# A change to a kernel

A Trainium2 kernel in raw Bass. Each change is traced through the code before it is run; then its result is given, and at the end why.

## The inputs

The reference program's inputs, by name, type and shape:

~~~text
x: float32 [16, 128, 128]
ctx_2048: float32 [16, 128, 256]
itok_Bx1_68_817: int32 [16, 1]
mask_BxS2_if0: int32 [16, 128]
mask_BxS2_fk1: float32 [16, 128]
g_xattn: float32 [4]
g_ffn: float32 [4]
L0_xattn_b: float32 [128]
L0_ffn_Wg: float32 [8, 128]
L0_ffn_bg: float32 [8]
L0_ffn_W1: float32 [8, 512, 128]
L0_ffn_b1: float32 [8, 512]
L0_ffn_W3: float32 [8, 512, 128]
L0_ffn_b3: float32 [8, 512]
L0_ffn_W2: float32 [8, 128, 512]
L0_ffn_b2: float32 [8, 128]
L1_xattn_W_in: float32 [128, 128]
L1_xattn_b_in: float32 [128]
L1_xattn_g_res: float32 [128]
L1_xattn_g_init: float32 [256]
L1_ffn_w1_w: float32 [512, 128]
L1_ffn_w1_s: float32 [512]
L1_ffn_w2_w: float32 [512, 128]
L1_ffn_w2_s: float32 [512]
L1_ffn_h1_w: float32 [512, 512]
L1_ffn_h1_s: float32 [512]
L1_ffn_h2_w: float32 [512, 512]
L1_ffn_h2_s: float32 [512]
L1_ffn_w3_w: float32 [128, 512]
L1_ffn_w3_s: float32 [128]
L2_xattn_W_src: float32 [256, 256]
L2_xattn_b_src: float32 [256]
L2_xattn_W_tgt: float32 [128, 128]
L2_xattn_b_tgt: float32 [128]
L2_xattn_W_out: float32 [128, 256]
L2_xattn_b_out: float32 [128]
L2_ffn_Wg: float32 [128, 8]
L2_ffn_bg: float32 [8]
L2_ffn_W1: float32 [8, 128, 512]
L2_ffn_b1: float32 [8, 512]
L2_ffn_W2: float32 [8, 512, 128]
L2_ffn_b2: float32 [8, 128]
L2_ffn_gamma: float32 [128]
L2_ffn_beta: float32 [128]
L3_xattn_w_qkv: float32 [384, 128]
L3_xattn_w_proj: float32 [128, 128]
L3_xattn_b_proj: float32 [128]
L3_ffn_router_w: float32 [128, 8]
L3_ffn_router_b: float32 [8]
L3_ffn_we_gate: float32 [8, 128, 128]
L3_ffn_we_up: float32 [8, 128, 128]
L3_ffn_we_down: float32 [8, 128, 128]
~~~

## The kernel

This version passes the check below. Parts that the changes do not touch are left out, as marked.

~~~python
from contextlib import ExitStack
import numpy as np
import concourse.bass as bass
from concourse import mybir
F32 = mybir.dt.float32
F32R = mybir.dt.float32r
I32 = mybir.dt.int32
U32 = mybir.dt.uint32
ALU = mybir.AluOpType
ACT = mybir.ActivationFunctionType
AX = mybir.AxisListType
NBAT = 16
# ... lines 13 to 52 left out
class Names:
    OWN = [f"{n}{i}" for n in ("xg", "ga", "ys") for i in range(4)]
# ... lines 55 to 69 left out
class Kernel:
    def __init__(self, nc, ctx, A, out):
        self.nc, self.ctx, self.A, self.out = nc, ctx, A, out
        self.sig = Names(nc, ctx)
# ... lines 74 to 79 left out
        sb = self.sb
        self.X = sb(ctx, "X", [128, NBAT, 128])
        self.CTX = sb(ctx, "CTX", [128, NBAT, 256])
        self.DEP = sb(ctx, "DEP", [128, NBAT, 128])
# ... lines 84 to 103 left out
    def sb(self, stack, name, shape, dt=F32):
        return stack.enter_context(self.nc.sbuf_tensor(name, shape, dt))
# ... lines 106 to 114 left out
    def ws(self, hi, n, a=0, b=None):
        s, e = WSP[n]
        return (self.WSh if hi else self.WSl)[:, s + a:(s + b if b is not None else e)]
    def wt(self, n, a=0, b=None):
        s, e = WSP[n]
        return self.WS[:, s + a:(s + b if b is not None else e)]
# ... lines 121 to 150 left out
        nc, A, sig = self.nc, self.A, self.sig
# ... lines 152 to 169 left out
        dve, st = self.nc.vector, self.ST[:, slot, :]
# ... lines 171 to 200 left out
    def __init__(self, K, st, tag, HD, NB, NV, extra=0):
        self.K, self.HD, self.NB, self.NV = K, HD, NB, NV
# ... lines 203 to 208 left out
        sb = K.sb
# ... lines 210 to 222 left out
        K = self.K
# ... lines 224 to 226 left out
        pool, K, HD, po = self.K.nc.gpsimd, self.K, self.HD, self.K.po
# ... lines 228 to 233 left out
        act, K, HD, n = self.K.nc.scalar, self.K, self.HD, self.NV * self.WO // 128
# ... lines 235 to 268 left out
        sp, sig = self.K.nc.sync, self.K.sig
# ... lines 270 to 286 left out
        pe, sig = self.K.nc.tensor, self.K.sig
# ... lines 288 to 290 left out
        pe, sig, K = self.K.nc.tensor, self.K.sig, self.K
# ... lines 292 to 336 left out
        pe, sig, NB = self.K.nc.tensor, self.K.sig, self.NB
# ... lines 338 to 347 left out
        pe, sig = self.K.nc.tensor, self.K.sig
# ... lines 349 to 351 left out
        act, sig = self.K.nc.scalar, self.K.sig
# ... lines 353 to 357 left out
        act, sig = self.K.nc.scalar, self.K.sig
# ... lines 359 to 364 left out
        act, sig = self.K.nc.scalar, self.K.sig
# ... lines 366 to 370 left out
        dve, sig, src = self.K.nc.vector, self.K.sig, self.K.SA[:, :]
# ... lines 372 to 385 left out
        dve, sig, dv, NH, HD = self.K.nc.vector, self.K.sig, self.K.dv, self.NH, self.HD
        o3 = self.rows(T[:, 0:self.WO])
        on = self.ON[:, b % 2, :]
# ... lines 389 to 393 left out
                          rc.to_broadcast([128, NH, HD]), ALU.mult).then_inc(sig("on").sem, 1)
# ... lines 395 to 398 left out
        pe, sig = self.K.nc.tensor, self.K.sig
# ... lines 400 to 406 left out
        pe, sig = self.K.nc.tensor, self.K.sig
# ... lines 408 to 413 left out
        pe, sig = self.K.nc.tensor, self.K.sig
# ... lines 415 to 417 left out
class Attn0:
    LAST = NBAT + 3
    def __init__(self, K, st, early):
        self.K, self.early = K, early
# ... lines 422 to 434 left out
        K = self.K
# ... lines 436 to 448 left out
        K, sig, sp = self.K, self.K.sig, self.K.nc.sync
# ... lines 450 to 456 left out
        K, sig, sp = self.K, self.K.sig, self.K.nc.sync
# ... lines 458 to 462 left out
        K, H, sig, sp = self.K, self.H, self.K.sig, self.K.nc.sync
# ... lines 464 to 500 left out
        K, H, sig, pe = self.K, self.H, self.K.sig, self.K.nc.tensor
# ... lines 502 to 552 left out
        K, H, sig, act = self.K, self.H, self.K.sig, self.K.nc.scalar
# ... lines 554 to 580 left out
        K, sig, dve, dv = self.K, self.K.sig, self.K.nc.vector, self.K.dv
# ... lines 582 to 590 left out
        K, H, sig, dve, dv = self.K, self.H, self.K.sig, self.K.nc.vector, self.K.dv
# ... lines 592 to 632 left out
        K, sig, dve, dv, SQ = self.K, self.K.sig, self.K.nc.vector, self.K.dv, self.K.SQ
# ... lines 634 to 640 left out
        K, sig, pool, po = self.K, self.K.sig, self.K.nc.gpsimd, self.K.po
# ... lines 642 to 658 left out
        K, sig, dve, dv = self.K, self.K.sig, self.K.nc.vector, self.K.dv
        st, rs = K.ST[:, 4, :], K.RS[:, 4, :]
# ... lines 661 to 673 left out
        K, sig, dve, dv = self.K, self.K.sig, self.K.nc.vector, self.K.dv
        st, rs = K.ST[:, 4, :], K.RS[:, 4, :]
# ... lines 676 to 687 left out
    def dve_depool_read(self, g, part, T):
        K, sig, dve = self.K, self.K.sig, self.K.nc.vector
# ... lines 690 to 692 left out
        elif part == 2:
            dve.wait_ge(*sig("dep_sum")(g + 1))
            dve.tensor_tensor(K.DEP[:, 4 * g:4 * g + 4, :], T.rearrange("p (b d) -> p b d", b=4),
                              K.br("bin").unsqueeze(1).to_broadcast([128, 4, 128]), ALU.add).then_inc(sig("dep").sem, 1)
    def dve_depool(self, g, part):
        K, sig, dve, dv = self.K, self.K.sig, self.K.nc.vector, self.K.dv
# ... lines 699 to 720 left out
        K, sig, pool = self.K, self.K.sig, self.K.nc.gpsimd
# ... lines 722 to 727 left out
        K, H, sig, pool = self.K, self.H, self.K.sig, self.K.nc.gpsimd
# ... lines 729 to 753 left out
        self.K, self.XB, self.banks = K, XB, banks
    def dve_normal(self, g, n, slot):
        K = self.K
# ... lines 757 to 760 left out
        K, pe = self.K, self.K.nc.tensor
# ... lines 762 to 764 left out
        K, act = self.K, self.K.nc.scalar
# ... lines 766 to 768 left out
        K, dve, c = self.K, self.K.nc.vector, slice(512 * g, 512 * g + 512)
        dve.wait_ge(*K.sig("xt_hi")(n))
        dve.tensor_tensor(K.XTl[:, c], T, K.XTh[:, c].bitcast(F32), ALU.subtract).then_inc(K.sig("xt_lo").sem, 1)
class Early:
    def __init__(self, K, st, tag, raw0, src, WN, parts, behind, bank):
        self.K, self.raw0, self.src, self.WN, self.parts = K, raw0, src, WN, parts
# ... lines 775 to 786 left out
        K, dve, dv, st = self.K, self.K.nc.vector, self.K.dv, self.K.ST[:, 5 + g, :]
# ... lines 788 to 794 left out
        K, pool, po = self.K, self.K.nc.gpsimd, self.K.po
# ... lines 796 to 804 left out
        K, act = self.K, self.K.nc.scalar
# ... lines 806 to 811 left out
        K, pe = self.K, self.K.nc.tensor
# ... lines 813 to 815 left out
        K, act = self.K, self.K.nc.scalar
# ... lines 817 to 819 left out
        K, dve, c = self.K, self.K.nc.vector, slice(512 * g, 512 * g + 512)
        dve.wait_ge(*K.sig("xt_hi")(g + 1))
        dve.tensor_tensor(K.XTl[:, c], T, K.XTh[:, c].bitcast(F32), ALU.subtract).then_inc(K.sig("xt_lo").sem, 1)
    def pe(self, s, freed):
        g = self.turn_at.get(s)
        if g is not None:
# ... lines 826 to 834 left out
        K, dve = self.K, self.K.nc.vector
# ... lines 836 to 848 left out
        K, pool = self.K, self.K.nc.gpsimd
# ... lines 850 to 856 left out
class Router:
    TILES = 23
    def __init__(self, K, st, tag, raw0, wname, bname, gate, tgcol, behind, bank, chunks):
        self.K, self.tag, self.raw0, self.gate, self.tgcol, self.behind = K, tag, raw0, gate, tgcol, behind
        self.wname, self.bname, self.chunks = wname, bname, chunks
        self.T = K.PS[bank][:, :]
        sb = K.sb
# ... lines 864 to 890 left out
    def counts(self):
        return {"r_consts": 1, "f_stats": 4, "f_rsqrt": 4, "xn": 4, "xn_turned": 4, "r_xt": 4, "logits": 4,
                "logits_read": 4, "w_diff": 2, "w_pow": 2, "sums": 2, "ranked": 2, "rank_read": 2, "pos": 2,
# ... lines 894 to 898 left out
        K, act = self.K, self.K.nc.scalar
# ... lines 900 to 904 left out
        K = self.K
# ... lines 906 to 908 left out
    def sp(self, s):
        K, sp, sig = self.K, self.K.nc.sync, self.K.sig
# ... lines 911 to 914 left out
        if g is not None:
            self.sp_normal(g)
    def sp_normal(self, g):
        K, sp, sig = self.K, self.K.nc.sync, self.K.sig
# ... lines 919 to 926 left out
    def pe(self, s, freed):
        g = self.turns(s)
        if g is not None:
            freed = self.pe_turn(g, freed)
        g = self.phase(s, 3)
        if g is not None and g < 2:
# ... lines 933 to 942 left out
        K, pe, sig = self.K, self.K.nc.tensor, self.K.sig
# ... lines 944 to 949 left out
        K, pe, sig = self.K, self.K.nc.tensor, self.K.sig
# ... lines 951 to 960 left out
    def pe_rank(self, h, freed):
        K, pe, sig = self.K, self.K.nc.tensor, self.K.sig
        for r in freed:
            pe.wait_ge(*r)
        pe.wait_ge(*sig("sums")(h + 1))
# ... lines 966 to 972 left out
        K, pe, sig, n = self.K, self.K.nc.tensor, self.K.sig, 2 * h + j + 1
# ... lines 974 to 984 left out
        K, pe, sig, T, sel = self.K, self.K.nc.tensor, self.K.sig, self.T, self.SEL[0:64, h, 0:self.TILES]
# ... lines 986 to 993 left out
    def act(self, s):
        g = self.phase(s, 1)
        if g is not None:
            self.act_normal(g)
        g = self.turns(s)
        if g is not None:
# ... lines 1000 to 1003 left out
        K, act, sig = self.K, self.K.nc.scalar, self.K.sig
# ... lines 1005 to 1013 left out
        K, act, sig = self.K, self.K.nc.scalar, self.K.sig
# ... lines 1015 to 1024 left out
        K, sig, dve = self.K, self.K.sig, self.K.nc.vector
# ... lines 1026 to 1029 left out
        sig, dve, op = self.K.sig, self.K.nc.vector, self.dve_small
# ... lines 1031 to 1045 left out
    def dve_second(self, h):
        sig, dve, op, rm, b = self.K.sig, self.K.nc.vector, self.dve_small, self.RM, slice(8 * h, 8 * h + 8)
# ... lines 1048 to 1054 left out
        dve.tensor_reduce(self.OREP[:, :].rearrange("p (e i) -> p e i", e=E8),
                          o.rearrange("p b e -> p e b").unsqueeze(2).to_broadcast([128, E8, 8, 8]), AX.X,
                          ALU.add).then_inc(sig("sums").sem, 1)
    def dve_weights(self, h):
        K, sig, dve, op = self.K, self.K.sig, self.K.nc.vector, self.dve_small
# ... lines 1060 to 1063 left out
        if self.tgcol is None:
# ... lines 1065 to 1071 left out
        K, sig, dve, op = self.K, self.K.sig, self.K.nc.vector, self.dve_small
# ... lines 1073 to 1088 left out
        K, sig, dve, n = self.K, self.K.sig, self.K.nc.vector, 2 * h + j
# ... lines 1090 to 1097 left out
        K, sig, dve, n = self.K, self.K.sig, self.K.nc.vector, 2 * h + j + 1
# ... lines 1099 to 1110 left out
        K, sig, dve, T, n = self.K, self.K.sig, self.K.nc.vector, self.T, self.TILES
# ... lines 1112 to 1117 left out
        K, dve, sig, dv = self.K, self.K.nc.vector, self.K.sig, self.K.dv
        st = K.ST[:, 5 + g, :]
# ... lines 1120 to 1126 left out
    def dve(self, s):
        g = self.phase(s, 0)
        if g is not None:
            self.dve_stats(g)
        g = self.phase(s, 3)
        if g is not None and g < 2:
# ... lines 1133 to 1149 left out
        K, pool, sig = self.K, self.K.nc.gpsimd, self.K.sig
# ... lines 1151 to 1156 left out
    def pool(self, s):
        K, pool, po, sig = self.K, self.K.nc.gpsimd, self.K.po, self.K.sig
# ... lines 1159 to 1161 left out
        if g is not None:
# ... lines 1163 to 1178 left out
        K, pool, sig = self.K, self.K.nc.gpsimd, self.K.sig
# ... lines 1180 to 1182 left out
        K, pool, sig, n = self.K, self.K.nc.gpsimd, self.K.sig, 2 * h + j
# ... lines 1184 to 1196 left out
        K = self.K
# ... lines 1198 to 1203 left out
class Router2(Router):
    homes = 4
    def normal_home(self, st):
        return self.K.DEP[:, :, :].rearrange("p (g b) d -> p g (b d)", g=4)
    def weights(self, st):
        K = self.K
# ... lines 1210 to 1388 left out
class Routed:
    HALF = Router.TILES
    NT = 2 * Router.TILES
    def __init__(self, K, st, router, bank, target):
# ... lines 1393 to 1403 left out
        self.sums = Sums(K, self.BRAW[:, 0:1024].rearrange("p (b j d) -> p b j d", b=4, j=2), 0, 8, target)
        K.ys = self.ys = [K.nc.dram_tensor(f"ys{tag}{h}", (self.HALF * 128, 128), F32, kind="Internal").ap() for h in range(2)]
    def counts(self):
        n = self.NT
        return self.R.counts() | self.sums.counts() | {
# ... lines 1409 to 1431 left out
    def sum_of(self, t):
        b = t - self.HALF - 6
        return b // 2 if b >= 0 and b % 2 == 0 and b // 2 < 8 else None
# ... lines 1435 to 1468 left out
    def pool(self):
        for t in range(3):
            self.pool_gather(t)
        for t in range(self.NT):
# ... lines 1473 to 1476 left out
            b = self.sum_of(t)
            if b is not None:
# ... lines 1479 to 1482 left out
                self.sums.pool(b)
# ... lines 1484 to 1592 left out
    def dve(self):
# ... lines 1594 to 1596 left out
        for i in range(self.NT + 3):
# ... lines 1598 to 1614 left out
            b = self.sum_of(i - 3)
            if b is not None:
                self.sums.dve(b)
# ... lines 1618 to 1653 left out
class Routed0(Routed):
    NB = 1152
    def __init__(self, K, st, router):
        super().__init__(K, st, router, 5, lambda b: K.X[:, b, :])
# ... lines 1658 to 1665 left out
    def sum_of(self, t):
        k = t - self.HALF - 5
        return k if 0 <= k < 4 else k // 2 + 2 if 4 < k < 13 and k % 2 == 1 else None
# ... lines 1669 to 1704 left out
    def counts(self):
        n = self.NT
        return super().counts() | Lead.counts() | {"h2": n, "tt": n, "st": n, "w2_hi": 8, "w2_lo": 6, "w2_lo_p": 2} | {"w2_in": 16}
# ... lines 1708 to 1710 left out
        K, sig = self.K, self.K.sig
        K.nc.sync.wait_ge(*sig("bi")(1))
        K.nc.sync.dma_start(self.BRAW[:, 0:1024].rearrange("p (e k) -> p e k", e=2),
                            K.A["w0"][:, 4:6, 1024:1536]).then_inc(sig("w2_in").sem, 16)
        K.sp_raw(self.raw2 + 2, K.A["w0"][:, 6:8, 1024:1536], 1024)
    def second_weights(self, c):
        a = slice(512 * (c % 2), 512 * (c % 2) + 512)
        src = self.BRAW[:, a] if c in (4, 5) else self.K.raw(self.raw2 + min(c // 2, 2))[:, a]
        src = src.rearrange("p (k d) -> p k d", k=4)
        return self.W2[:, c, :, 0:128], self.W2[:, c, :, 128:256], src
    def act_more(self, a, b):
        K, act, sig = self.K, self.K.nc.scalar, self.K.sig
        for c in range(a, b):
            hi, _, src = self.second_weights(c)
            if c in (0, 2, 6):
                act.wait_ge(*K.raw_ready(self.raw2 + min(c // 2, 2)))
            elif c == 4:
                act.wait_ge(*sig("w2_in")(16))
            act.copy(hi, src).then_inc(sig("w2_hi").sem, 1)
    def pool_more(self, t):
        K, pool, sig = self.K, self.K.nc.gpsimd, self.K.sig
        for c in (6, 7) if t == 1 else ():
            hi, lo, src = self.second_weights(c)
            pool.wait_ge(*sig("w2_hi")(c + 1))
            pool.tensor_tensor(lo, src, hi.bitcast(F32), ALU.subtract).then_inc(sig("w2_lo_p").sem, 1)
    def dve_more(self, a, b):
        K, dve, sig = self.K, self.K.nc.vector, self.K.sig
        for c in range(a, b):
            hi, lo, src = self.second_weights(c)
            dve.wait_ge(*sig("w2_hi")(c + 1))
            dve.tensor_tensor(lo, src, hi.bitcast(F32), ALU.subtract).then_inc(sig("w2_lo").sem, 1)
    def pe_first(self, t, v):
        K, pe, sig = self.K, self.K.nc.tensor, self.K.sig
        if t >= 2:
            pe.wait_ge(*sig("sg")(t - 1))
        self.pe_product(t, v, K.PS[t % 2], 0, 512, 0).then_inc(sig("h1").sem, 1)
        if t >= 2:
            pe.wait_ge(*sig("tt")(t - 1))
        self.pe_product(t, v, K.PS[2 + t % 2], 512, 512, 512).then_inc(sig("h2").sem, 1)
    def act_first(self, t):
        K, act, sig = self.K, self.K.nc.scalar, self.K.sig
        act.wait_ge(*sig("h1")(t + 1))
        if t >= 2:
            act.wait_ge(*sig("tt")(t - 1))
        act.activation(self.SG[:, t % 2, :], K.PS[t % 2], ACT.Silu).then_inc(sig("sg").sem, 1)
    def act_units(self, t):
        pass
    def dve_first(self, t):
        K, dve, sig = self.K, self.K.nc.vector, self.K.sig
        dve.wait_ge(*sig("h2")(t + 1))
        dve.wait_ge(*sig("sg")(t + 1))
        if t >= 2:
            dve.wait_ge(*sig("t_turned")(t - 1))
        dve.tensor_tensor(self.TT[:, t % 2, :], K.PS[2 + t % 2], self.SG[:, t % 2, :], ALU.mult).then_inc(sig("tt").sem, 1)
    def pe_units(self, t):
        K, pe, sig = self.K, self.K.nc.tensor, self.K.sig
        pe.wait_ge(*sig("tt")(t + 1))
        if t >= 1:
            pe.wait_ge(*sig("st")(t))
        K.turn4(pe, K.PS[4], self.TT[:, t % 2, :]).then_inc(sig("t_turned").sem, 1)
    def dve_units(self, t):
        K, dve, sig = self.K, self.K.nc.vector, self.K.sig
        dve.wait_ge(*sig("t_turned")(t + 1))
        if t >= 2:
            dve.wait_ge(*sig("second")(t - 1))
        dve.tensor_scalar(self.ST[:, t % 2, :], K.PS[4][:, :], 1.0, None, ALU.is_gt).then_inc(sig("st").sem, 1)
    def pe_second(self, t, v):
        K, pe, sig = self.K, self.K.nc.tensor, self.K.sig
        y = self.ybank(t)
        if t == 0:
            pe.wait_ge(*sig("w2_lo")(6))
            pe.wait_ge(*sig("w2_lo_p")(2))
        if t >= 1:
            pe.wait_ge(*sig("y")(t))
        pe.wait_ge(*sig("st")(t + 1))
        for k in range(4):
            pe.matmul(y, self.ST[:, t % 2, 128 * k:128 * k + 128],
                      self.W2[:, bass.DynSlice(v, 1), k, :].rearrange("p o d -> p (o d)"), start=(k == 0), stop=False)
        pe.matmul(y[:, 0:128], self.ONE[:, t % 4, :], self.BI[:, 1024:1152], start=False, stop=True).then_inc(sig("second").sem, 1)
class Routed2(Routed):
# ... lines 1791 to 1800 stand in the diff
        K, pe, sig = self.K, self.K.nc.tensor, self.K.sig
        if t >= 2:
            pe.wait_ge(*sig("sg")(t - 1))
        self.pe_product(t, v, K.PS[t % 2], 0, 512, 0).then_inc(sig("h1").sem, 1)
    def act_first(self, t):
        K, act, sig = self.K, self.K.nc.scalar, self.K.sig
        act.wait_ge(*sig("h1")(t + 1))
        if t >= 2:
            act.wait_ge(*sig("t_turned")(t - 1))
        act.activation(self.SG[:, t % 2, :], K.PS[t % 2], ACT.Gelu).then_inc(sig("sg").sem, 1)
    def dve_first(self, t):
        pass
    def pe_units(self, t):
        K, pe, sig = self.K, self.K.nc.tensor, self.K.sig
        pe.wait_ge(*sig("sg")(t + 1))
        if t >= 2:
            pe.wait_ge(*sig("sl")(t - 1))
        K.turn4(pe, K.PS[4 + t % 2], self.SG[:, t % 2, :]).then_inc(sig("t_turned").sem, 1)
    def act_units(self, t):
        K, act, sig = self.K, self.K.nc.scalar, self.K.sig
        act.wait_ge(*sig("t_turned")(t + 1))
        if t >= 2:
            act.wait_ge(*sig("second")(t - 1))
        act.copy(self.SH[:, t % 2, :], K.PS[4 + t % 2][:, :]).then_inc(sig("sh").sem, 1)
    def dve_units(self, t):
        K, dve, sig = self.K, self.K.nc.vector, self.K.sig
        dve.wait_ge(*sig("sh")(t + 1))
        dve.tensor_tensor(self.SL[:, t % 2, :], K.PS[4 + t % 2][:, :], self.SH[:, t % 2, :].bitcast(F32), ALU.subtract).then_inc(sig("sl").sem, 1)
    def pe_second(self, t, v):
        K, pe, sig = self.K, self.K.nc.tensor, self.K.sig
        y = self.ybank(t)
        if t >= 1:
            pe.wait_ge(*sig("y")(t))
        pe.wait_ge(*sig("sl")(t + 1))
        for k in range(4):
            w = self.R.W2[:, bass.DynSlice(v, 1), k, :].rearrange("p o d -> p (o d)")
            c = slice(128 * k, 128 * k + 128)
            pe.matmul(y, self.SH[:, t % 2, c], w, start=(k == 0), stop=False)
            pe.matmul(y[:, 0:128], self.SL[:, t % 2, c], self.R.W2[:, bass.DynSlice(v, 1), k, 0:128].rearrange("p o d -> p (o d)"),
                      start=False, stop=False)
        pe.matmul(y[:, 0:128], self.ONE[:, t % 4, :], self.BI[:, 512:640], start=False, stop=True).then_inc(sig("second").sem, 1)
class Experts3(Experts):
    TGCOL = 7
    two_banks = False
    LOGITS, LTURN, ROUTE, WEIGHTS = 4, 5, 5, 12
    order = list(range(32))
    early, late = 7, {8: 7}
    def __init__(self, K, st, early):
        super().__init__(K, st, early, "3", "Wr3", "rb3", False, 1, 3, 8)
        self.SG = K.sb(st, "SG3", [128, 3, 512])
        self.TC = K.DEP[:, :, :].rearrange("p (n b) d -> p n (b d)", n=4)
        self.WD = K.sb(st, "WD3", [128, E8, 128])
        self.HID = K.sb(st, "HID3", [128, NBAT, 512])
    def counts(self):
        n = len(self.seq)
        return super().counts() | {"h2": n, "prod": n, "tc": n, "fin": 4, "wd": 16}
    def w_freed(self, e):
        return self.K.sig("h2")(4 * (e + 1))
    def cbs_freed(self, n):
        return self.K.sig("tc")(n + 1)
    def turned(self, g):
        return self.K.PS[4 + g][:, :]
    def ybank(self, g):
        return self.K.PS[4 + g][:, :]
    def bank1(self, i):
        return self.K.PS[(2 * i) % 4][:, :]
    def bank2(self, i):
        return self.K.PS[(2 * i + 1) % 4][:, :]
    def hidden(self, i):
        return self.HID[:, i % NBAT, :]
    @staticmethod
    def weighed(i):
        return max(0, min(2 * (i - 12), i + 1, 32))
    @staticmethod
    def summed(i):
        return max(0, min(2 * (i - 13), i - 2, 32))
    def split_of(self, i):
        return {0: 1, 2: 2, 5: 3, 9: 4, 13: 5, 17: 6, 21: 7}.get(i)
    def sp(self):
        K, sig = self.K, self.K.sig
        K.nc.sync.dma_start(self.WD[:, :, :], K.A["w3"][:, :, 256:384]).then_inc(sig("wd").sem, 16)
        super().sp()
    def pe(self):
        K, sig, pe = self.K, self.K.sig, self.K.nc.tensor
        N = len(self.seq)
        for i in range(N + 3):
# ... lines 1887 to 1908 left out
            for j in range(self.summed(i - 1), self.summed(i)):
                self.pe_second(j)
        for g in range(NGRP):
            pe.wait_ge(*sig("fin")(g + 1))
            if g == 0:
                pe.wait_ge(*sig("sg")(N))
                pe.wait_ge(*sig("prod")(N))
            K.turn4(pe, K.PS[g][:, :], self.acc(g)).then_inc(sig("f_turned").sem, 1)
    def pe_second(self, j):
        K, sig, pe = self.K, self.K.sig, self.K.nc.tensor
        e, g, k = self.seq[j]
        if j == 0:
            pe.wait_ge(*sig("wd")(16))
            pe.wait_ge(*sig("logits_read")(1))
            pe.wait_ge(*sig("ctt")(1))
        pe.wait_ge(*sig("tc")(j + 1))
        pe.matmul(self.ybank(g), self.WD[:, e, :], self.TC[:, j % 4, :], start=(e == 0),
                  stop=(e == E8 - 1)).then_inc(sig("second").sem, 1)
    def act(self):
        K, sig, act = self.K, self.K.sig, self.K.nc.scalar
        N = len(self.seq)
        for i in range(N):
            act.wait_ge(*sig("h1")(i + 1))
            if i >= 3:
                act.wait_ge(*sig("prod")(i - 2))
            act.activation(self.SG[:, i % 3, :], self.bank1(i), ACT.Silu).then_inc(sig("sg").sem, 1)
            if i == 0:
                self.early_part.act_normal(3)
            if i == 1:
                self.early_part.act_hi(3, self.turned(3))
            if i == self.LOGITS:
                for h in range(NGRP):
                    self.act_logits(h, self.turned(h))
            if i == self.WEIGHTS:
                self.act_weights(K.PS[6][:, :])
        for g in range(NGRP):
            act.wait_ge(*sig("second")(N - 3 + g))
            act.copy(self.acc(g), self.ybank(g)).then_inc(sig("fin").sem, 1)
    def dve(self):
        K, sig, dve = self.K, self.K.sig, self.K.nc.vector
        self.early_part.dve_stats(3)
        N = len(self.seq)
        for i in range(N):
            dve.wait_ge(*sig("h2")(i + 1))
            dve.wait_ge(*sig("sg")(i + 1))
            if i >= NBAT:
                dve.wait_ge(*sig("tc")(i - NBAT + 1))
            dve.tensor_tensor(self.hidden(i), self.bank2(i), self.SG[:, i % 3, :], ALU.mult).then_inc(sig("prod").sem, 1)
            if i == 1:
                self.early_part.dve_lo(3, self.turned(3))
            f = self.split_of(i)
            if f:
                self.dve_lo_part(f, 0, 1)
            if self.ROUTE <= i < self.ROUTE + 6:
                for r in range(3):
                    self.dve_route(3 * (i - self.ROUTE) + r, K.PS[5][:, :])
            for j in range(self.weighed(i - 1), self.weighed(i)):
                dve.wait_ge(*self.cbs_ready(j))
                dve.wait_ge(*sig("prod")(j + 1))
                if j >= 4:
                    dve.wait_ge(*sig("second")(j - 3))
                dve.tensor_tensor(self.TC[:, j % 4, :], self.hidden(j), self.cb(j), ALU.mult).then_inc(sig("tc").sem, 1)
        for g in range(NGRP):
            self.dve_finish(g, K.PS[g][:, :])
    def pool(self):
        K, pool = self.K, self.K.nc.gpsimd
        self.early_part.pool_rsqrt(3)
        for i in range(len(self.seq)):
            f = self.split_of(i)
            if f:
                self.hi_part(f, 0, 1, pool).then_inc(K.sig("w_hi").sem, 1)
            if i == self.ROUTE + 3:
                self.pool_power()
    def sp_out(self):
        K, sp, sig = self.K, self.K.nc.sync, self.K.sig
        for g in range(NGRP):
            sp.wait_ge(*sig("f_read")(g + 1))
            sp.dma_start(K.out[:, 4 * g:4 * g + 4, :], K.X[:, 4 * g:4 * g + 4, :]).then_inc(sig(f"out{g}").sem, 16)
        for g in range(NGRP):
            sp.wait_ge(*sig(f"out{g}")(16))
class Sums:
    def __init__(self, K, home, first, n, target):
# ... lines 1991 to 1997 stand in the diff
            for r in K.results:
                pool.wait_ge(*r)
        if k >= self.homes:
            pool.wait_ge(*sig("summed")(k - self.homes + 1))
        for j in range(2):
            pool.indirect_dma_start(self.GA[:, k % self.homes, j, :], None, K.ys[b // 8],
                                    bass.IndirectOffsetOnAxis(ap=K.PI[:, j, b:b + 1], axis=0)).then_inc(sig(f"ga{k % 4}").sem, 16)
    def dve(self, b):
        K, dve, sig, dv, k = self.K, self.K.nc.vector, self.K.sig, self.K.dv, b - self.first
        x = self.target(b)
        dve.wait_ge(*sig(f"ga{k % 4}")(32 * (k // 4 + 1)))
        dve.scalar_tensor_tensor(out=x, in0=self.GA[:, k % self.homes, 0, :], scalar=K.W[:, 0, b:b + 1], in1=x, op0=ALU.mult,
                                 op1=ALU.add).then_inc(*dv.up())
        dve.wait_ge(*dv.now())
        dve.scalar_tensor_tensor(out=x, in0=self.GA[:, k % self.homes, 1, :], scalar=K.W[:, 1, b:b + 1], in1=x, op0=ALU.mult,
                                 op1=ALU.add).then_inc(sig("summed").sem, 1)
class Lead:
    def __init__(self, K, st):
        self.K = K
        flat = K.CTX[:, :, :].rearrange("p b d -> p (b d)")
        self.XB, self.LP = (flat[:, 512 * i:512 * i + 512] for i in range(2))
        self.XH, self.XL = (K.sb(st, f"LD{n}", [128, 512], F32R)[:, :] for n in "HL")
        self.T = K.PS[5][:, :]
    @staticmethod
    def counts():
        return {"l_stats": 2, "l_rsqrt": 2, "l_xn": 2, "l_turned": 2, "l_hi": 2, "l_lo": 2, "l_win": 1, "l_read": 1}
    def dve_stats(self, n, slot):
        K, dve, dv, st = self.K, self.K.nc.vector, self.K.dv, self.K.ST[:, slot, :]
        for i in range(4):
            dve.bn_stats(st[:, 8 + 6 * i:14 + 6 * i], K.X[:, i, :]).then_inc(*dv.up())
        for i in range(4):
            dve.wait_ge(dv.sem, dv.n - 3 + i)
            ins = dve.bn_aggr(st[:, 2 * i:2 * i + 2], st[:, 8 + 6 * i:14 + 6 * i])
        ins.then_inc(K.sig("l_stats").sem, 1)
    def pool_rsqrt(self, n, slot, rms):
        K, pool, po = self.K, self.K.nc.gpsimd, self.K.po
        rs, mv = K.RS[:, slot, :], K.ST[:, slot, 0:8].rearrange("p (b c) -> p b c", c=2)
        mul, add = (1.0 + LN_EPS, LN_EPS * LN_EPS) if rms else (1.0, LN_EPS)
        pool.wait_ge(*K.sig("l_stats")(n))
        pool.tensor_scalar(rs[:, 4:8], mv[:, :, 0], -1.0, 1.0, ALU.mult, ALU.mult).then_inc(*po.up())
        pool.tensor_scalar(rs[:, 0:4], mv[:, :, 1], mul, add, ALU.mult, ALU.add).then_inc(*po.up())
        pool.wait_ge(*po.now())
        pool.tensor_tensor(rs[:, 0:4], rs[:, 0:4], K.HALF[:, 0:4], ALU.pow).then_inc(*po.up())
        pool.wait_ge(*po.now())
        pool.tensor_tensor(rs[:, 4:8], rs[:, 4:8], rs[:, 0:4], ALU.mult).then_inc(K.sig("l_rsqrt").sem, 1)
    def act_normal(self, n, slot):
        K, act, rs = self.K, self.K.nc.scalar, self.K.RS[:, slot, :]
        act.wait_ge(*K.sig("l_rsqrt")(n))
        if n == 2:
            act.wait_ge(*K.sig("l_turned")(1))
        for i in range(4):
            ins = act.activation(self.XB[:, 128 * i:128 * i + 128], K.X[:, i, :], ACT.Identity,
                                 scale=rs[:, i:i + 1], bias=rs[:, 4 + i:5 + i])
        ins.then_inc(K.sig("l_xn").sem, 1)
    def pe_turn(self, n):
        K, pe = self.K, self.K.nc.tensor
        if n == 2:
            pe.wait_ge(*K.sig("l_read")(1))
        pe.wait_ge(*K.sig("l_xn")(n))
        K.turn4(pe, self.T, self.XB).then_inc(K.sig("l_turned").sem, 1)
    def act_hi(self, n):
        K, act = self.K, self.K.nc.scalar
        act.wait_ge(*K.sig("l_turned")(n))
        if n == 2:
            act.wait_ge(*K.sig("l_win")(1))
        act.copy(self.XH, self.T).then_inc(K.sig("l_hi").sem, 1)
    def dve_lo(self, n):
        K, dve = self.K, self.K.nc.vector
        dve.wait_ge(*K.sig("l_hi")(n))
        dve.tensor_tensor(self.XL, self.T, self.XH.bitcast(F32), ALU.subtract).then_inc(K.sig("l_lo").sem, 1)
    def pe_win(self):
        K, pe = self.K, self.K.nc.tensor
        pe.wait_ge(*K.sig("l_lo")(1))
        for i in range(4):
            c = slice(128 * i, 128 * i + 128)
            ins = K.three(pe, self.T[:, c], self.XH[:, c], self.XL[:, c], K.ws(1, "Win"), K.ws(0, "Win"))
        ins.then_inc(K.sig("l_win").sem, 1)
    def dve_residual(self):
        K, dve, dv = self.K, self.K.nc.vector, self.K.dv
        xs, dp = (t[:, 0:4, :].rearrange("p b d -> p (b d)") for t in (K.X, K.DEP))
# ... lines 2078 to 2083 left out
class Mlp:
# ... lines 2085 to 2087 left out
    def __init__(self, K, st, raw0):
        self.K, self.raw0 = K, raw0
        K.features(st, "1")
        self.sums = Sums(K, K.sb(st, "GA0", [128, 8, 2, 128]), 8, 8, lambda b: K.X[:, b, :])
# ... lines 2092 to 2101 left out
    def counts(self):
        return self.sums.counts() | {
# ... lines 2104 to 2236 left out
    def dve_stats1(self, g):
        K, sig, dve = self.K, self.K.sig, self.K.nc.vector
        if g >= 2:
            dve.wait_ge(*sig("summed")(4 * g - 4))
        K.dve_stats(g, [K.X[:, 4 * g + i, :] for i in range(4)])
    def dve_residual(self, g):
        K, sig, dve, dv = self.K, self.K.sig, self.K.nc.vector, self.K.dv
        xs = K.X[:, 4 * g:4 * g + 4, :].rearrange("p b d -> p (b d)")
        dp = K.DEP[:, 4 * g:4 * g + 4, :].rearrange("p b d -> p (b d)")
# ... lines 2246 to 2256 left out
    def dve(self):
        K, sig, dve, F = self.K, self.K.sig, self.K.nc.vector, self.F
        self.dve_w1(0, 4)
        for g in range(NGRP):
            f = g + 1
            for k in range(4):
# ... lines 2263 to 2272 left out
                if f < NGRP:
                    if k < 2:
                        if f >= 2:
                            self.sums.dve(4 * f + 2 * k)
                            self.sums.dve(4 * f + 2 * k + 1)
# ... lines 2278 to 2304 left out
    def pool(self):
        K, sig, pool = self.K, self.K.sig, self.K.nc.gpsimd
        for g in range(NGRP):
            f = g + 1
            for a in range(12):
# ... lines 2310 to 2318 left out
                if a in (3, 5, 7, 11) and g + 2 < NGRP:
                    self.sums.pool(4 * (g + 2) + (3, 5, 7, 11).index(a))
# ... lines 2321 to 2336 left out
class Attn2(Projected):
    LAST = NBAT + 4
    BIAS = "bout"
    def __init__(self, K, st, early):
# ... lines 2341 to 2347 left out
        self.FK = K.DEP
# ... lines 2349 to 2472 left out
            if 0 <= b3 < NBAT:
                H.act_exp(b3, 0)
            if 0 <= b1 < NBAT:
                H.act_largest(b1, A[:, 384:512]).then_inc(sig("nmt").sem, 1)
            self.early.act(s)
    def act_features(self, s):
        K, sig, act, A = self.K, self.K.sig, self.K.nc.scalar, self.K.PS[5][:, :]
        act.wait_ge(*sig("x_turned")(s + 1))
        if s >= 7:
            act.wait_ge(*sig("outp")(s - 6))
        if s >= 2:
            act.wait_ge(*sig("proj")(s - 1))
        act.copy(self.FC[:, s % 2, :], A[:, 0:256])
        act.copy(self.FT[:, s % 7, :], A[:, 256:384]).then_inc(sig("ft").sem, 1)
    def dve_rows(self, b, T):
        K, sig, dve = self.K, self.K.sig, self.K.nc.vector
        dve.wait_ge(*sig("kq")(b + 1))
        if b == 0:
            dve.wait_ge(*sig("fk")(32))
        if b >= 2:
            dve.wait_ge(*sig(f"keys_in{(b - 2) % 4}")(16 * ((b - 2) // 4 + 1)))
            dve.wait_ge(*self.H.queries_in(b - 2))
        dve.scalar_tensor_tensor(out=self.KQ[:, b % 2, 0, :], in0=T[:, 0:128], scalar=K.vc("bk"), in1=self.FK[:, b, :],
                                 op0=ALU.add, op1=ALU.mult)
        dve.scalar_tensor_tensor(out=self.KQ[:, b % 2, 1, :], in0=T[:, 128:256], scalar=self.BQ[:, :], in1=self.FK[:, b, :],
                                 op0=ALU.add, op1=ALU.mult).then_inc(sig("kqc").sem, 1)
    def dve(self):
        K, H, sig, dve, dv = self.K, self.H, self.K.sig, self.K.nc.vector, self.K.dv
        B, C = K.PS[6][:, :], K.PS[7][:, :]
        K.dve_stats(0, [K.X[:, 0, :]])
        K.dve_stats(1, [K.X[:, 1, :]])
        H.init(dve, K.cp("qx"))
        dve.wait_ge(*sig("fk")(32))
        dve.tensor_scalar(self.NEG[:, :], self.F16[:, :], 0.0, NEG, ALU.is_equal, ALU.mult).then_inc(sig("neg").sem, 1)
        for s in range(0, self.LAST + 1):
            b1, b4, b5 = s - 1, s - 4, s - 5
            if s < NBAT:
                self.dve_rows(s, B)
            if 0 <= b1 < NBAT:
                H.dve_max(b1, 0)
            if s + 2 < NBAT:
                K.dve_stats((s + 2) % 4, [K.X[:, s + 2, :]])
            if 0 <= b4 < NBAT:
                dve.wait_ge(*sig("o_turned")(b4 + 1))
            elif 0 <= b5:
                dve.wait_ge(*sig("outp")(b5 + 1))
            if s < NBAT:
                dve.wait_ge(*sig("proj")(s + 1))
                if s >= 2:
                    dve.wait_ge(*sig("vv")(s - 1))
                dve.tensor_tensor(self.TV[:, s % 2, :], C[:, 0:128], K.br("bsrc")[:, 128:256], ALU.add).then_inc(sig("tv").sem, 1)
            if 0 <= b4 < NBAT:
                H.dve_out(b4, C[:, 256:512])
            if 0 <= b5:
                self.dve_result(b5, C[:, 128:256], 2)
            self.early.dve(s)
    def pool(self):
        K, H, sig, pool = self.K, self.H, self.K.sig, self.K.nc.gpsimd
        self.pool_xn(0)
        H.constant_rows(pool, self.KT[:, :, :].rearrange("p b k -> p (b k)"), 32, K.cp("kx")).then_inc(sig("kx").sem, 1)
        self.pool_xn(1)
        H.init_values()
        for s in range(0, self.LAST + 1):
            if s + 2 < NBAT:
                self.pool_xn(s + 2)
            if s < NBAT:
                pool.wait_ge(*sig("tv")(s + 1))
                if s >= 4:
                    pool.wait_ge(*sig("pv")(s - 3))
                H.pool_values(s % 4, self.TV[:, s % 2, :], K.MK[:, s:s + 1]).then_inc(sig("vv").sem, 1)
            self.early.pool(s)
class Attn3(Projected):
    LAST = NBAT + 4
    BIAS = "bproj"
    def __init__(self, K, st, early):
        self.K, self.early = K, early
        sb = K.sb
        self.XN = sb(st, "XN6", [128, 2, 128])
        self.FT = sb(st, "FT6", [128, 2, 128])
        self.UT = sb(st, "UT6", [128, 2, 128])
# ... lines 2553 to 2569 stand in the diff
    def pool_root(self, b):
        K, sig, pool, po, slot = self.K, self.K.sig, self.K.nc.gpsimd, self.K.po, (4, 8)[b % 2]
        rs = K.RS[:, slot, 0:1]
        pool.wait_ge(*sig("e_stats")(b + 1))
        pool.tensor_scalar(rs, K.ST[:, slot, 1:2], 1.0, LN_EPS, ALU.mult, ALU.add).then_inc(*po.up())
        pool.wait_ge(*po.now())
        pool.tensor_tensor(rs, rs, K.HALF[:, 0:1], ALU.pow).then_inc(sig("e_rsqrt").sem, 1)
    def dve_mixed(self, b):
        K, sig, dve, dv, slot = self.K, self.K.sig, self.K.nc.vector, self.K.dv, (4, 8)[b % 2]
        r = K.DEP[:, b, :]
        dve.wait_ge(*sig("e_rsqrt")(b + 1))
        dve.scalar_tensor_tensor(out=r, in0=r, scalar=K.ST[:, slot, 0:1], in1=K.GB[:, 0, :], op0=ALU.subtract,
                                 op1=ALU.mult).then_inc(*dv.up())
        dve.wait_ge(*dv.now())
        dve.scalar_tensor_tensor(out=K.X[:, b, :], in0=r, scalar=K.RS[:, slot, 0:1], in1=K.X[:, b, :], op0=ALU.mult,
                                 op1=ALU.add).then_inc(*dv.up())
        dve.wait_ge(*dv.now())
        K.dve_stats(b % 4, [K.X[:, b, :]])
    def keys_constant(self, eng, g):
        K = self.K
        self.H.constant_rows(eng, self.KT[:, 4 * g:4 * g + 4, :].rearrange("p b k -> p (b k)"), 16, K.cp("kx")).then_inc(K.sig(f"kx{g}").sem, 1)
    def sp_keys(self, g):
        K, sig, sp = self.K, self.K.sig, self.K.nc.sync
        sp.wait_ge(*sig(f"kx{g}")(1))
        sp.dma_start(self.KT[0:128:4, 4 * g:4 * g + 4, :], K.A["keys"][:, 4 * g:4 * g + 4, :]).then_inc(sig(f"context_in{g}").sem, 16)
    def counts(self):
        n = NBAT
        return self.H.counts() | self.sums.counts() | {"e_stats": n, "e_rsqrt": n, "scaled_q": 1, "stats": n, "vv": n, "vself": n, "xn1": n, "x_biased": n, "x_turned": n,
                                  "u_turned": n, "ft": n, "ut": n, "kq": n, "kqc": n, "proj": n, "outp": n,
                                  "x_done": n} | {f"keys_in{i}": 16 * 4 for i in range(4)} | {f"kx{i}": 1 for i in range(5)} | {f"context_in{i}": 16 for i in range(4)}
    def sp(self):
        K, H, sig, sp = self.K, self.H, self.K.sig, self.K.nc.sync
        self.sp_keys(0)
        for s in range(0, self.LAST + 1):
            b2 = s - 2
            if s == 4:
                self.early.sp()
            if 1 <= s < 4:
                self.sp_keys(s)
            if s < NBAT:
                sp.wait_ge(*sig("kqc")(s + 1))
                if s == 0:
                    sp.wait_ge(*sig("kx4")(1))
                if s >= 4:
                    sp.wait_ge(*sig("s2")(H.fills(s - 3)))
                elif s == 0:
                    sp.wait_ge(*sig("qc")(1))
                H.sp_rows(self.KT[0:128:4, NBAT + s % 4, :], self.KQ[:, s % 2, 128:256], sig(f"keys_in{s % 4}").sem)
                H.sp_queries(s, self.KQ[:, s % 2, 0:128])
            if 0 <= b2 < NBAT:
                H.sp_largest(b2)
    def pe(self):
        K, H, sig, pe = self.K, self.H, self.K.sig, self.K.nc.tensor
        A, B, C = (K.PS[i][:, :] for i in (5, 6, 7))
        read_a, read_b, read_c = [], [sig("scaled_q")(1)], []
        unused = lambda n: K.unused(4, n)
        unused(80)
        for s in range(0, self.LAST + 1):
            b1, b2, b3, b4, b5 = (s - i for i in range(1, 6))
            own1, own3 = NBAT + b1 % 4, NBAT + b3 % 4
            moving = lambda r, c: self.KT[r, b1 % NBAT:own1 + 1:own1 - b1 % NBAT, c:c + 128]
            keys = lambda kb, r, c: self.KT[r, own3 if kb else b3 % NBAT, c:c + 128]
            slots = [b4 % 4, 4 + b4 % 4]
            def scores(j):
                H.pe_scores(j, b1, moving, b3, keys)
            def values(h):
                if 0 <= b4 < NBAT:
                    if h == 0:
                        pe.wait_ge(*sig("vv")(b4 + 1))
                        pe.wait_ge(*sig("vself")(b4 + 1))
                        if b4 >= 1:
                            pe.wait_ge(*sig("ot")(b4))
                    ins = H.pe_values(b4, slots, h, h + 4)
                    if h == 12:
                        ins.then_inc(sig("pv").sem, 1)
            if s < NBAT:
                for r in read_a:
                    pe.wait_ge(*r)
                pe.wait_ge(*sig("xn1")(s + 1))
                pe.transpose(A[:, 0:128], self.XN[:, s % 2, :], K.ident).then_inc(sig("x_turned").sem, 1)
# ... lines 2650 to 2709 left out
                        H.act_exp(b3, j)
            if s < NBAT:
                act.wait_ge(*sig("x_turned")(s + 1))
                if s >= 2:
                    act.wait_ge(*sig("proj")(s - 1))
                act.copy(self.FT[:, s % 2, :], A[:, 0:128]).then_inc(sig("ft").sem, 1)
            exps(0)
            if 0 <= b5:
                act.wait_ge(*sig("u_turned")(b5 + 1))
            if 0 <= b2 < NBAT:
                H.act_largest(b2, C[:, 0:128]).then_inc(sig("nmt").sem, 1)
            if 0 <= b5:
                if b5 >= 2:
                    act.wait_ge(*sig("outp")(b5 - 1))
                act.copy(self.UT[:, b5 % 2, :], C[:, 128:256]).then_inc(sig("ut").sem, 1)
            exps(1)
            if s < NBAT:
                act.wait_ge(*sig("kq")(s + 1))
                if s >= 2:
                    act.wait_ge(*sig(f"keys_in{(s - 2) % 4}")(16 * ((s - 2) // 4 + 1)))
                    act.wait_ge(*H.queries_in(s - 2))
                act.copy(self.KQ[:, s % 2, :], B[:, 0:256]).then_inc(sig("kqc").sem, 1)
            exps(2)
            if 0 <= b4 < NBAT:
                H.act_gather(b4)
            exps(3)
            self.early.act(s)
    def dve(self):
        K, H, sig, dve, dv = self.K, self.H, self.K.sig, self.K.nc.vector, self.K.dv
        A, B, C = (K.PS[i][:, :] for i in (5, 6, 7))
        self.keys_constant(dve, 4)
        self.keys_constant(dve, 0)
        H.constant_rows(dve, H.QT[:, :, :].rearrange("p i w -> p (i w)"), 16, 0.0).then_inc(sig("qc").sem, 1)
        for b in range(3):
            self.dve_shift(b)
        self.dve_sum(0)
        self.dve_sum(1)
        self.dve_mixed(0)
        self.dve_sum(2)
        self.dve_mixed(1)
        for s in range(0, self.LAST + 1):
            b1, b4, b5 = s - 1, s - 4, s - 5
            def largest(j):
                if 0 <= b1 < NBAT:
                    H.dve_max(b1, j)
            largest(0)
            if s + 2 < NBAT:
                self.dve_mixed(s + 2)
            largest(1)
            if s + 3 < NBAT:
                self.dve_sum(s + 3)
            largest(2)
            if s < NBAT:
                dve.wait_ge(*sig("proj")(s + 1))
                if s == 0:
                    dve.wait_ge(*sig("sums_made")(1))
                if s >= 4:
                    dve.wait_ge(*sig("pv")(s - 3))
                dve.tensor_copy(H.rows(H.VV[:, 4 + s % 4, :])[:, :, 0:8],
                                A[:, 128:256].rearrange("p (h d) -> p h d", d=8)).then_inc(sig("vself").sem, 1)
            if 0 <= b5:
                self.dve_result(b5, C[:, 256:384], 3)
            if s + 3 < NBAT:
                self.dve_shift(s + 3)
            largest(3)
            if 0 <= b4 < NBAT:
                if b4 >= 2:
                    dve.wait_ge(*sig("u_turned")(b4 - 1))
                H.dve_out(b4, B)
            if s < 3:
                self.keys_constant(dve, 1 + s)
            self.early.dve(s)
    def pool(self):
        K, H, sig, pool = self.K, self.H, self.K.sig, self.K.nc.gpsimd
        pool.tensor_scalar(K.wt("Wqkv", 0, 128), K.wt("Wqkv", 0, 128), 8.0 ** -0.5, 1.0, ALU.mult, ALU.mult).then_inc(
            sig("scaled_q").sem, 1)
        self.pool_root(0)
        self.pool_root(1)
        self.pool_xn(0)
        self.pool_root(2)
# ... lines 2790 to 2796 stand in the diff
            if s + 2 < NBAT:
                self.pool_xn(s + 2)
            if s < NBAT:
                if s >= 4:
                    pool.wait_ge(*sig("pv")(s - 3))
                H.pool_values(s % 4, K.CTX[:, s, 128:256], 1.0).then_inc(sig("vv").sem, 1)
            self.early.pool(s)
def programs(P):
    P.sp()
    P.pool()
    P.act()
    P.pe()
    P.dve()
def first_two(K):
    with ExitStack() as both:
        router = Router0(K, both, "0", 0, "Wg0", "bg0", True, 4, 4, 6, 16)
        with ExitStack() as st:
            P = Attn0(K, st, router)
            programs(P)
            K.end_phase(P.counts())
        with ExitStack() as st:
            P = Routed0(K, st, router)
            programs(P)
            K.end_phase(P.counts())
def third_two(K):
    with ExitStack() as both:
        router = Router2(K, both, "2", 19, "Wg2", "bg2", False, None, 5, 6, 16)
        with ExitStack() as st:
            P = Attn2(K, st, router)
            programs(P)
            K.end_phase(P.counts())
        with ExitStack() as st:
            P = Routed2(K, st, router)
            programs(P)
            K.end_phase(P.counts())
def last_two(K):
    with ExitStack() as both:
        K.features(both, "3")
        early = Early(K, both, "3", 27, K.A["w3"], 256, 2, 5, 5)
        with ExitStack() as st:
            P = Attn3(K, st, early)
            programs(P)
            K.end_phase(P.counts())
        with ExitStack() as st:
            P = Experts3(K, st, early)
            programs(P)
            P.sp_out()
def flamingo_kernel(nc, A, out):
    with ExitStack() as ctx:
        K = Kernel(nc, ctx, A, out)
        K.setup()
        with ExitStack() as lead:
            K.lead = Lead(K, lead)
            first_two(K)
            with ExitStack() as st:
                P = Mlp(K, st, 11)
                programs(P)
                K.end_phase(P.counts())
        third_two(K)
        last_two(K)
def constants():
    f = np.float32
    dt = float(-np.log(-np.expm1(f(-1e-3))))
    a, bc = float(np.exp(f(-dt))), float(np.exp(f(-1e-3)))
    i = np.arange(128)
    k = i[:, None] - i[None, :]
    dec = np.where(k >= 0, np.power(a, np.maximum(k, 0).astype(np.float64)) * bc, 0.0).astype(f)
    dec[np.abs(dec) < 1.2e-38] = 0
    cols = {"ident": np.eye(128, dtype=f), "tri": (i[:, None] <= i[None, :]).astype(f), "dec": dec,
            "iota": np.broadcast_to(i.astype(f), (128, 128)), "ones": np.ones((128, 128), f),
            "iop": i.astype(f)[:, None]}
    cols["kx"], cols["qx"] = ((i % 32 == r).astype(f)[:, None] for r in (31, 1))
    cols["before"] = (i[:, None] < i[None, :]).astype(f)
    cols["ecol"] = np.broadcast_to((i // 8 % 8).astype(f)[:, None], (128, 128))
    cols["first"] = (i[:, None] // 8 < np.arange(E8)[None, :]).astype(f)
    cols["i128"], cols["i32"] = (i % 8 * 128).astype(f)[:, None], np.where(i < 64, i % 32, 99).astype(f)[:, None]
    cpack = np.concatenate([cols[n] for n, _ in CP_COLS], axis=1)
    return np.ascontiguousarray(cpack)
def kernel(**inputs):
    import concourse.bacc as bacc
# ... lines 2877 to 2942 left out
~~~

## The check

Each version is built for the chip and then run in the instruction-level simulator with its race detector on. The run must end, and the outputs must be finite and agree with the reference within bounds. A version can fail by a data race, a semaphore race, a deadlock, NaN or inf, wrong values, a read of memory that it has not written, or a refusal by the build. The simulator fills memory that was never written with NaN and refuses most reads of bytes that still belong to an earlier tile.

## Change 1, to the kernel above

~~~diff
--- before.py
+++ after.py
@@ -1791,10 +1791,14 @@
     NB = 640
     def __init__(self, K, st, router):
         super().__init__(K, st, router, 3, lambda b: K.DEP[:, b, :])
+        self.sums.n = 6
         self.SH, self.SL = (K.sb(st, f"SU{n}2", [128, 2, 512], F32R) for n in "HL")
     def counts(self):
         n = self.NT
         return super().counts() | {"sh": n, "sl": n}
+    def sum_of(self, t):
+        b = super().sum_of(t)
+        return b if b is not None and b < 6 else None
     def first_done(self, t):
         return self.K.sig("h1")(t + 1)
     def pe_first(self, t, v):
@@ -1991,7 +1995,7 @@
         self.K, self.GA, self.first, self.n, self.target = K, home, first, n, target
         self.homes = home.shape[1]
     def counts(self):
-        return {"summed": self.n} | {f"ga{i}": 32 * self.n // 4 for i in range(4)}
+        return {"summed": self.n} | {f"ga{i}": 32 * len(range(i, self.n, 4)) for i in range(4)}
     def pool(self, b):
         K, pool, sig, k = self.K, self.K.nc.gpsimd, self.K.sig, b - self.first
         if k == 0:
@@ -2553,17 +2557,17 @@
         self.KQ = sb(st, "KQ6", [128, 2, 256])
         self.H = Heads3(K, st, "6", 8, 2, 8)
         self.KT = sb(st, "KT6", [128, NBAT + 4, 512])
-        self.sums = Sums(K, K.sb(st, "GA2", [128, 8, 2, 128]), 8, 8, lambda b: K.DEP[:, b, :])
+        self.sums = Sums(K, K.sb(st, "GA2", [128, 8, 2, 128]), 6, 10, lambda b: K.DEP[:, b, :])
     def dve_shift(self, b):
         K, dve = self.K, self.K.nc.vector
         dve.tensor_tensor(K.X[:, b, :], K.X[:, b, :], K.GB[:, 1, :], ALU.add).then_inc(*K.dv.up())
     def dve_sum(self, b):
         K, sig, dve, dv, slot = self.K, self.K.sig, self.K.nc.vector, self.K.dv, (4, 8)[b % 2]
-        if b >= 8:
+        if b >= 6:
             self.sums.dve(b)
         st = K.ST[:, slot, :]
-        if b >= 8:
-            dve.wait_ge(*sig("summed")(b - 7))
+        if b >= 6:
+            dve.wait_ge(*sig("summed")(b - 5))
         dve.bn_stats(st[:, 8:14], K.DEP[:, b, :]).then_inc(*dv.up())
         dve.wait_ge(*dv.now())
         dve.bn_aggr(st[:, 0:2], st[:, 8:14]).then_inc(sig("e_stats").sem, 1)
@@ -2790,7 +2794,7 @@
         self.pool_xn(1)
         pool.wait_ge(*sig("sums_made")(1))
         for s in range(0, self.LAST + 1):
-            if 8 <= s + 4 < NBAT:
+            if 6 <= s + 4 < NBAT:
                 self.sums.pool(s + 4)
             if s + 3 < NBAT:
                 self.pool_root(s + 3)
~~~

### Trace

1. The hunks, in order.
 - Routed2.__init__: `self.sums.n = 6`, so the phase's Sums object announces six batches.
 - Routed2.sum_of: filters the base schedule to b < 6, for both pool and dve. Batches 6 and 7 leave the phase.
 - Sums.counts: `32 * self.n // 4` becomes `32 * len(range(i, self.n, 4))` for ga0 to ga3.
 - Attn3.__init__: Sums gets first=6 and n=10; GA2 stays [128, 8, 2, 128].
 - Attn3.dve_sum: threshold 8 becomes 6, and the wait becomes `summed` at b-5.
 - Attn3.pool: gathers begin at s+4 = 6, so s=2 instead of s=4.

2. Routed2 schedule. The base gives b = t-29, returned halved when even: t=29→0, 31→1, ... 39→5, 41→6, 43→7. The filter returns None at t=41 and t=43. Pool calls `self.sum_of(t)` and dve calls `self.sum_of(i - 3)`, so both stop at b=5. Each side drops the same two batches, and no DVE wait is left without its gather. Lines 1479 to 1482 around the pool call are left out.

3. Does removing batches 6 and 7 remove a wait that another access needs? In Sums.pool with homes = 4 (BRAW, b=4), k=6 waited for `summed` 3 and k=7 for `summed` 4, only to protect their own BRAW slots 2 and 3. Nothing is written there in their place. The DVE waits on ga2 and ga3 at 64 protected only their own reads. The remaining k=4 waits `summed` 1 and k=5 waits `summed` 2, both reachable from batches 0 and 1.

4. Counts in Routed2. Gathers use ga{k%4}, two DMAs of 16 each. k=0..5 gives ga0: 0,4 → 64; ga1: 1,5 → 64; ga2: 2 → 32; ga3: 3 → 32. The new formula gives 64, 64, 32, 32. The old one would have given 48 each, so that hunk is required. `summed` is announced as 6 and incremented six times. `self.sums.n` is set after super().__init__ and counts() is called later, at `K.end_phase(P.counts())`, so 6 is read.

5. Other users of the formula. Routed0 and Mlp have n=8: len(range(i, 8, 4)) = 2, hence 64, as `32*8//4` gave. Attn3 has n=10: k=0,4,8 on ga0 → 96; 1,5,9 on ga1 → 96; 2,6 on ga2 → 64; 3,7 on ga3 → 64. The formula agrees with each.

6. Attn3 targets. `self.first` = 6, so k = b-6. For b=6 and 7 the source is `K.ys[b // 8]` = ys[0], the half that Routed2 used for these batches; b=8..15 read ys[1]. PI[:, j, b] and W[:, j, b] are indexed by the absolute b, so the same columns are read. They and DEP live in K and still serve batches 8 to 15 in this phase. The ys tensors are DRAM tensors reached through `K.ys`, which Routed2's constructor set last.

7. Are ys[0] rows complete when the gather of b=6 starts? k == 0 now falls on b=6, so `for r in K.results: pool.wait_ge(*r)` runs before the first Attn3 gather. In Routed2 the same pool queue had already waited for results before its own k == 0 gather of ys[0], and `end_phase` lies between. The definition of K.results is left out, but the wait is met earlier in the queue, before every ys access of this phase.

8. DVE values. dve_sum(6): sums.dve uses k=0, waits ga0 at 32, and its second scalar_tensor_tensor raises `summed` to 1; the next wait is `summed` at 6-5 = 1. Middle, b=10: k=4, ga0 at 64, `summed` 5. Last, b=15: k=9, ga1 at 32*(2+1) = 96, `summed` 10. Every value is reached exactly, and bn_stats reads DEP[:, b, :] after the accumulation has finished.

9. Home reuse is new here: k=8 and k=9 wrap to GA2 slots 0 and 1, whereas the earlier eight never wrapped. Could the gather of b=14 overwrite slot 0 before DVE has read it? `if k >= self.homes: pool.wait_ge(*sig("summed")(k - self.homes + 1))` gives `summed` 1 for k=8 and 2 for k=9. The first of a batch's two DVE reads is ordered by `dve.wait_ge(*dv.now())`, and the second carries the `summed` increment, so both reads of the slot are closed.

10. Shared semaphores: the Trainium skill, on DMA, warns that two DMAs in flight on one semaphore let a wait pass on mixed increments. Can k=4's gather (b=10, pool s=6) be in flight before DVE passes ga0 at 32 for b=6? Pool at s=3 runs pool_root(6), which waits `e_stats` 7; that is raised by dve_sum(6), after its ga0 wait. Pool s=6 comes later. For k=8 (b=14, s=10) against k=4 (b=10): pool_root(10) at s=7 waits `e_stats` 11. The two DMAs of one batch share a semaphore, but 32 needs both complete.

11. Deadlock at the earlier start. Pool s=0 needs `e_stats` 4, from dve_sum(3) at DVE s=0; pool s=1 needs dve_sum(4) at DVE s=1. Pool s=2 issues b=6 with only the results waits, then root 5 needs dve_sum(5) at DVE s=2. DVE first needs ga0 at s=3 in dve_sum(6), preceded there by dve_mixed(5), which needs root 5 at pool s=2. Neither requires a later pool step. At s=10, `summed` 1 came from DVE s=3; at s=11, `summed` 2 came from DVE s=4. No cycle appears.

12. Do the partial DEP rows 6 and 7 meet another reader first? dve_mixed(6) runs at DVE s=4, after dve_sum(6) at s=3; dve_mixed(7) at s=5 follows dve_sum(7) at s=4. dve_shift touches X only. Experts3's TC reuse of DEP is a phase later. Router2 uses DEP as the home of its XNB, but Routed2's batches already accumulate into DEP after that use. The printed lines show no reader between.

13. Legality and space: shapes and engines of the gathers and accumulates are unchanged, and no tensor grows.

14. Forecast: no fault found. The riskiest new access is the refill of GA2 slots 0 and 1 by k=8 and 9, closed by the `summed` wait under `k >= self.homes`. The remaining doubt lies in the unseen K.results and the hidden Routed lines. The version should pass.

Verdict before the run: it passes the check (chance of passing: 88 in 100).

### Result

The version passed the check. It also gave the right result on a Trainium2 chip.

## Why change 1 passed

A near version failed with a semaphore race:

~~~text
SemaphoreRace: DVE (I-19075) waits for semaphore $205 s_ga0 >= 208, which can be met by Pool (I-16180) (incremented it to 208) and also by Pool (I-16183) (incremented it to 224): on hardware the wait may pass after either.
~~~

From that version to this one:

~~~diff
--- before.py
+++ after.py
@@ -1996,5 +1996,5 @@
         self.homes = home.shape[1]
     def counts(self):
-        return {"summed": self.n} | {f"ga{i}": 32 * self.n // 4 for i in range(4)}
+        return {"summed": self.n} | {f"ga{i}": 32 * len(range(i, self.n, 4)) for i in range(4)}
     def pool(self, b):
         K, pool, sig, k = self.K, self.K.nc.gpsimd, self.K.sig, b - self.first
~~~

The place that could most easily break is the agreement between `counts()` and the increments on ga0 to ga3. With `self.sums.n = 6`, batches k=0 to 5 put two gathers of 16 each on `ga{k % 4}`: 64, 64, 32, 32. `32 * len(range(i, self.n, 4))` gives exactly that.

The near version had `32 * self.n // 4`, 48 for each. How the next phase takes its base from these counts is in left-out lines, but the message's numbers fit it. Routed0 and Mlp raise ga0 by 64 each, to 128; Routed2 raises it by 64 more, to 192, while the count moves the base only to 128+48 = 176. Attn3's first wait, `32 * (k // 4 + 1)` at k=0, then becomes 176+32 = 208.

The first batch's two gathers take ga0 from 192 to 208 and 224, the two increments named for I-16180 and I-16183. One gather alone meets the wait. Per the Trainium skill on DMA, two transfers in flight on one semaphore finish independently and only the full count means that all data landed.

With the right count the base is 192, the wait is 224, and both transfers are needed. The rule, that the announced count must equal the real increments, comes from the code and the message.

The trace in hindsight. Step 4 decided it: it recounted 64, 64, 32, 32 against 48 and held the `counts` hunk required; step 8 checked the waits. It did not work out what the 48 would do: a wait at 208 instead of 224 on ga0.

Steps 7 and 12 leaned partly on left-out lines: the contents of `K.results`, and the Router2 and Routed2 code between. The pass closes for the simulator the doubts over the GA2 refill and the early start at s=2; the right result on the chip agrees with it.

To carry over. When the number of batches spread over rotating semaphores stops being a multiple of their number, recount each semaphore's increments for the phase and compare them with the announced total, because a wrong total shifts the next phase's waits.
